# A change to a kernel

A Trainium2 kernel in raw Bass. Each change is traced through the code before it is run; then its result is given, and at the end why.

## The inputs

From the reference program:

~~~python
kernel_name = 'mk_gps_d1_gnn_r32_6f88d7'
~~~

The reference program's inputs, by name, type and shape:

~~~text
x: float32 [625, 256]
src: int32 [20625]
dst: int32 [20625]
edge_attr_64: float32 [20625, 64]
L0_gnn_Wn: float32 [3, 256, 256]
L0_gnn_bn: float32 [3, 256]
L0_gnn_We: float32 [3, 64, 256]
L0_gnn_be: float32 [3, 256]
L0_gnn_Wc: float32 [3, 512, 256]
L0_gnn_bc: float32 [3, 256]
L0_gnn_gamma: float32 [3, 256]
L0_gnn_beta: float32 [3, 256]
L0_mix_t: float32 [4]
L0_mix_w_qkv: float32 [256, 384]
L0_mix_mem_kv: float32 [2, 4, 32, 4]
L0_mix_w_out: float32 [128, 256]
L0_mix_b_out: float32 [256]
L0_mix_g_out: float32 [256]
L0_mix_g_pre: float32 [256]
L0_ffn_w1s: float32 [255, 256]
L0_ffn_b1s: float32 [255]
L0_ffn_w2s: float32 [255, 256, 256]
L0_ffn_b2s: float32 [255, 256]
~~~

## The kernel

This version passes the check below. Parts that the changes do not touch are left out, as marked.

~~~python
import numpy as np
import concourse.bass as bass
from concourse import mybir
from contextlib import ExitStack
F32 = mybir.dt.float32
BF16 = mybir.dt.bfloat16
F16 = mybir.dt.float16
I32 = mybir.dt.int32
ALU = mybir.AluOpType
ACT = mybir.ActivationFunctionType
AX = mybir.AxisListType
N = 625
D = 256
TP = 128
NT = 5
R = NT * TP
LAST = N - 4 * TP
DE = 64
EP = 125
EB = 2 * EP
NB = 83
EG = 6
NG = -(-NB // EG)
HR = 7
ED = 3
WX = 11
# ... lines 27 to 31 left out
NL = 3
H, DH, MEM = 4, 32, 4
HID = H * DH
LEVELS = 8
NODES = 2 ** LEVELS - 1
LEAVES = 2 ** (LEVELS - 1)
WIN = 64
# ... lines 39 to 52 stand in the diff
TOP_V = (NW - 1) * WIN * 1025
TOP_PE = (RING - 1) * 4096 + (NW - 1) * D
TOP_E = 4095 * 4097
class Chain:
    def __init__(self, eng, sem):
        self.eng, self.sem, self.n = eng, sem, 0
# ... lines 59 to 61 left out
    def wait(self):
        self.eng.wait_ge(self.sem, self.n)
def rows(i):
    return TP if i < NT - 1 else LAST
def graph_layer(nc, x, src, dst, edge, Wn, bn, We, be, Wc, bc, gamma, beta, w_qkv, mem_kv, w_out, b_out, g_out,
                g_pre, w1s, b1s, w2s, b2s, out):
    ctx = ExitStack()
    with ctx:
        def sem(name):
            return ctx.enter_context(nc.semaphore(name))
        def sb(name, shape, dt=F32):
            return ctx.enter_context(nc.sbuf_tensor(name, shape, dt))
        def part(region, at, p, *dims):
            n = int(np.prod(dims))
            names = "abcd"[:len(dims)]
            flat = region[0:p, at:at + n]
            if len(dims) == 1:
                return flat
            return flat.rearrange(f"p ({' '.join(names)}) -> p {' '.join(names)}", **dict(zip(names, dims)))
        def part16(region, at, p, dt, *dims):
            n = int(np.prod(dims))
            names = "abcd"[:len(dims)]
            flat = region[0:p, at:at + n // 2].bitcast(dt)
            if len(dims) == 1:
                return flat
            return flat.rearrange(f"p ({' '.join(names)}) -> p {' '.join(names)}", **dict(zip(names, dims)))
        xin = sb("xin", [128, NT, D])
        acc = sb("acc", [128, NT, D])
# ... lines 90 to 100 left out
        ones_b = sb("ones_b", [128, 128], BF16)
        zeros_b = sb("zeros_b", [128, 512], BF16)
        below = sb("below", [128, 128], BF16)
        iota = sb("iota", [128, R], F16)
        row0 = sb("row0", [128, 1])
        kk = sb("kk", [128, U])
        bound = sb("bound", [128, 1])
        twice = sb("twice", [128, 1])
# ... lines 109 to 124 left out
        rv = sb("rv", [128, 2, NT])
        rstd = sb("rstd", [128, NT])
# ... lines 127 to 130 left out
        colp = sb("colp", [128, NT, LEVELS, 3], BF16)
        colr = sb("colr", [128, NT, LEVELS])
# ... lines 133 to 145 stand in the diff
        reg_w = sb("reg_w", [128, 5440])
        W12 = part(reg_w, 0, 128, 2, NL, 2 * D)
        hT = part(reg_w, 3072, 128, 2, R)
# ... lines 149 to 182 left out
        key_o = part(reg_q, 2992, EP, NB, 2)
        AT = part(reg_q, 0, 128, NT, R)
        sq = part(reg_q, 7680, 128, NT, D)
        z2 = part(reg_q, 3200, 128, NT, D)
        xhat = part(reg_q, 4480, 128, NT, D)
# ... lines 188 to 226 stand in the diff
        os_ = part(reg_q, 7680, 128, NT, D)
        fin = part(reg_q, 8960, 128, NT, D)
        ps = ctx.enter_context(nc.psum_tensor("ps", [128, 8, 512], F32))
        ps_flat = ps[:, :, :].rearrange("p b c -> p (b c)")
        in_idx, in_x, in_vec, in_we, in_bc, in_wq, in_mkv, in_wo, in_w1s, in_late = (
            sem(n) for n in ("in_idx", "in_x", "in_vec", "in_we", "in_bc", "in_wq", "in_mkv", "in_wo", "in_w1s",
# ... lines 233 to 245 stand in the diff
            "p_wnT", "s_wnT", "p_raug", "s_raug", "p_w12", "s_w12"))
        var_r, s_rstd, xn_ready, p_xnT, s_hT, wq_ready = (sem(n) for n in (
            "var_r", "s_rstd", "xn_ready", "p_xnT", "s_hT", "wq_ready"))
        ss_ready, s_nrm, s16_ready, p_qkv, s_qkv = (sem(n) for n in ("ss_ready", "s_nrm", "s16_ready", "p_qkv", "s_qkv"))
        p_att, v_mkv, v_km, v_sub, s_exp = (sem(n) for n in ("p_att", "v_mkv", "v_km", "v_sub", "s_exp"))
# ... lines 251 to 255 left out
        edges_end, w_keys, w_hot, w_done = (sem(n) for n in ("edges_end", "w_keys", "w_hot", "w_done"))
        E_tail, E_ready, heads_ready, p_rc, rc_ready, at_ready, ET_ones, ET_ready = (sem(n) for n in (
            "E_tail", "E_ready", "heads_ready", "p_rc", "rc_ready", "at_ready", "ET_ones", "ET_ready"))
        l_z2, l_z2e, l_y, l_st, l_r, l_sq, l_xh, l_t, l_hT = (sem(n) for n in (
# ... lines 260 to 269 stand in the diff
            "p_sort", "s_sort", "p_rows", "s_rows", "p_spread", "spread_read", "xs_ready"))
        lhs_full, used, lhs2_full, used2, cleared, added = (sem(n) for n in (
            "lhs_full", "used", "lhs2_full", "used2", "cleared", "added"))
# ... lines 273 to 279 stand in the diff
            _, values = nc.values_load_multi_w_load_instructions(
                ap, engines=[engine], min_val=0, max_val=top,
                skip_runtime_bounds_check_because="tables of columns that are clamped where they are made")
            return values
        def within(value, top):
            return nc.s_assert_within(value, 0, top,
                                      skip_runtime_bounds_check_because="fields of packed tables, clamped where they are made")
        block = ctx.enter_context(nc.Block())
        def edge_group(e, g):
            to, sem_ = raw[:, g % ED, :].rearrange("p (b c) -> p b c", b=EG), in_ed[g % ED]
            n = len(blocks(g)) - (g == NG - 1)
            frm = edge[g * EG * EB:(g * EG + n) * EB, :].rearrange("(b p c) f -> p b (c f)", p=EP, c=2)
# ... lines 292 to 300 left out
        def _(e):
            for j, v in ((1, dst), (0, src)):
                cut = (NB - 1) * EB
# ... lines 304 to 320 left out
            e.dma_start(gamma_b[:, :], gamma[NL - 1].partition_broadcast(128)).then_inc(in_late, 16)
            e.dma_start(beta_b[:, :], beta[NL - 1].partition_broadcast(128)).then_inc(in_late, 16)
            e.dma_start(b1_b[:, :], b1s.partition_broadcast(128)).then_inc(in_late, 16)
            e.dma_start(b2t[:, 0, :], b2s[0:128, :]).then_inc(in_late, 16)
            e.dma_start(b2t[0:127, 1, :], b2s[128:NODES, :]).then_inc(in_late, 16)
            e.dma_start(w_root[:, :, :], w2s[0].rearrange("(k p) d -> p k d", p=128)).then_inc(in_late, 16)
# ... lines 327 to 346 stand in the diff
                e.wait_ge(fin_ready, i + 1)
# ... lines 348 to 353 left out
        def _(e):
# ... lines 355 to 369 left out
            e.iota(iota[:, :], [[1, R]], base=0, channel_multiplier=0,
                   allow_small_or_imprecise_dtypes=True).then_inc(made, 1)
            c(e.memset(below[:, :], 1.0))
            c.wait()
            e.affine_select(out=below[:, :], in_=below[:, :], compare_op=ALU.is_gt, fill=0.0, base=0,
                            pattern=[[1, 128]], channel_multiplier=-1).then_inc(made, 1)
# ... lines 376 to 384 stand in the diff
                else:
                    ins.then_inc(made, 1)
            e.memset(ones_b[:, :], 1.0).then_inc(made, 1)
            e.memset(zeros_b[:, :], 0.0).then_inc(made, 1)
            c(e.memset(bd, 0.0))
            c.wait()
            for h in range(H):
# ... lines 392 to 395 left out
                else:
                    ins.then_inc(made, 1)
# ... lines 398 to 403 stand in the diff
            e.wait_ge(acc_ready, 1)
            c(e.memset(sel, 1.0))
# ... lines 406 to 422 left out
            for i in range(NT):
                e.wait_ge(l_xh, (NL - 1) * NT + i + 1)
                c(e.tensor_tensor(y[:, i, :], xhat[:, i, :], gamma_b[:, :], ALU.mult))
# ... lines 426 to 460 stand in the diff
            e.dma_start(xin[:, 0:NT - 1, :], x[0:4 * TP, :].rearrange("(t p) d -> p t d", p=TP)).then_inc(in_x, 16)
# ... lines 462 to 545 left out
            for l in range(NL):
# ... lines 547 to 558 left out
                for i in range(NT):
                    e.wait_ge(l_r, l * NT + i + 1)
                    e.activation(rstd[:, i:i + 1], rv[:, 1, i:i + 1], ACT.Sqrt).then_inc(l_sq, 1)
                    if i >= 2 and l < NL - 1:
                        relu(i - 2)
# ... lines 564 to 580 stand in the diff
            e.activation(gw[:, :, 0:NODES], gw[:, :, 0:NODES], ACT.Gelu).then_inc(s_gw, 1)
            e.wait_ge(s_gw, 1)
            e.wait_ge(p_root, 1)
            for i in range(NT):
                e.activation(root[:, i, :], ps[:, 5 + i // 2, (i % 2) * D:(i % 2 + 1) * D], ACT.Copy,
# ... lines 586 to 599 stand in the diff
                e.copy(xsT[:, k, c0:c1], ps[:, (0, 1, 2, 7)[m], 0:c1 - c0]).then_inc(s_sort, 1)
# ... lines 601 to 603 left out
            c(e.copy(leaf_rows[:, 0:512], ps[0:3 * LEVELS, 5, :]))
# ... lines 605 to 619 stand in the diff
        def _(e):
# ... lines 621 to 881 left out
            e.wait_ge(in_late, 96)
# ... lines 883 to 901 stand in the diff
            e.wait_ge(path_ready, 1)
            c(e.tensor_tensor(rb, leafm, iota[:, 0:LEAVES].unsqueeze(1).broadcast_to([128, NT, LEAVES]), ALU.mult))
            c.wait()
            c(e.tensor_reduce(out=cols[:, :, 0], in_=rb, axis=AX.X, op=ALU.add))
            c.wait()
# ... lines 907 to 914 stand in the diff
            c(e.tensor_reduce(out=rank_low[:, :], in_=rb, axis=AX.X, op=ALU.add))
            e.wait_ge(p_rk, 1)
# ... lines 917 to 922 left out
            e.tensor_tensor(rank[:, :], rank[:, :], rank_low[:, :], ALU.add).then_inc(v_rank, 1)
# ... lines 924 to 931 stand in the diff
            c.wait()
            c(e.tensor_tensor(colr[:, :, :], cols[:, :, :], colp[:, :, :, 0], ALU.subtract))
            c.wait()
# ... lines 935 to 974 stand in the diff
            c(e.tensor_scalar(slotf, slotf, RING - 1, 12, ALU.bitwise_and, ALU.logical_shift_left))
            c.wait()
            e.tensor_tensor(tab_pe[:, :], tab_pe[:, :], slotf, ALU.add).then_inc(tabs_u, 1)
            e.wait_ge(s_gwT, NT)
# ... lines 979 to 981 left out
            e.wait_ge(spread_read, 2)
            e.wait_ge(s_sort, 4)
            e.wait_ge(tabs_u, TABS["addresses"])
            c.wait()
# ... lines 986 to 1009 stand in the diff
                    if u % RU == 0:
                        offs = registers(tab_v[0:1, u:min(u + RU, U)], mybir.EngineType.DVE, TOP_V)
# ... lines 1012 to 1022 stand in the diff
                        level_rows(l + 1, 1)
                    if k == 3 and l == LEVELS - 1:
# ... lines 1025 to 1042 stand in the diff
                e.tensor_tensor(fin[:, i, :], ps[:, (5, 6, 7, 0, 1)[i], 0:D], acc[:, i, :], ALU.add).then_inc(fin_ready, 1)
        @block.tensor
        def _(e):
            def mm(to, lhsT, rhs, start, stop):
                return e.matmul(to, lhsT, rhs, start=start, stop=stop, skip_group_check=True)
# ... lines 1048 to 1252 left out
            for i in range(NT):
# ... lines 1254 to 1258 left out
                ins.then_inc(p_lg, 1)
            e.wait_ge(in_late, 96)
            for i in range(NT):
                for k in range(2):
# ... lines 1263 to 1268 stand in the diff
                to = ps[:, 3, i * LEAVES:(i + 1) * LEAVES] if i < 4 else ps[:, 4, 0:LEAVES]
                for j in range(i):
# ... lines 1271 to 1287 stand in the diff
                mm(to, gwT[:, 0, i * TP:(i + 1) * TP], b2t[:, 0, :], True, False)
                mm(to, gwT[0:127, 1, i * TP:(i + 1) * TP], b2t[0:127, 1, :], False, True).then_inc(p_b2, 1)
            def sort_tokens(m):
                k, (c0, c1) = m // 2, HALF[m % 2]
                for q in range(3):
                    for i in range(NT):
                        ins = mm(ps[:, (0, 1, 2, 7)[m], 0:c1 - c0], xp[:, q, i, k::2], Pm[:, i, c0:c1],
# ... lines 1295 to 1306 stand in the diff
                             Pm[:, i, c0:c1], i == 0, i == NT - 1)
            ins.then_inc(p_rows, 1)
            e.wait_ge(v_pre, 1)
            sort_tokens(2)
            sort_tokens(3)
            e.wait_ge(tabs_u, TABS["steps"])
            e.wait_ge(v_rank, 1)
            mm(ps[:, 4, 128:128 + 2 * U], ones_b[0:NW - 1, :], cmp.rearrange("p f u -> p (f u)"), True, True
# ... lines 1315 to 1328 stand in the diff
            for b in range(3):
                mm(ps[:, b, :], zeros_b[:, 0:128], zeros_b[:, :], True, True)
            e.wait_ge(spread_read, 2)
# ... lines 1332 to 1334 left out
            for l in SORTED:
                for k in range(UNITS[l]):
# ... lines 1337 to 1339 left out
                    if k == 1 and l < LEVELS - 1:
# ... lines 1341 to 1350 stand in the diff
                        if b < 2:
                            e.wait_ge(spread_read, 3 + b)
                    e.wait_ge(lhs_full, u + 1)
                    at_w = within(at[u % RU] & 4095, (NW - 1) * D)
                    at_n = within(at[u % RU] >> 12, RING - 1) * (2 * D)
                    for h in range(2):
# ... lines 1357 to 1363 stand in the diff
                    if second:
# ... lines 1365 to 1372 left out
            def unsort(i, w):
                ins = mm(ps[:, (5, 6, 7, 0, 1)[i], 0:D], PmT[:, w, i * TP:(i + 1) * TP], os_[:, w, :], w == 0, w == NT - 1)
# ... lines 1375 to 1381 stand in the diff
                    unsort(i, w)
# ... lines 1383 to 1400 left out
~~~

## The check

Each version is built for the chip and then run in the instruction-level simulator with its race detector on. The run must end, and the outputs must be finite and agree with the reference within bounds. A version can fail by a data race, a semaphore race, a deadlock, NaN or inf, wrong values, a read of memory that it has not written, or a refusal by the build. The simulator fills memory that was never written with NaN and refuses most reads of bytes that still belong to an earlier tile.

## Change 1, to the kernel above

~~~diff
--- before.py
+++ after.py
@@ -39,14 +39,19 @@
 NW = 10
 RING = 64
 PAIRS = RING // 2
-EARLY = PAIRS // 2
+EARLY = 25
+NS = 16
+HEAD = 8
 NLHS = 5
 RU = 12
 EPS_LN = 1e-5
 EPS_NORM = 1e-12
-SORTED = range(1, LEVELS)
-UNITS = [0] + [2 ** (l - 1) + NW - 1 for l in SORTED]
+SORTED = range(2, LEVELS)
+FIXED = [[n for n in range(2 ** l) if n < HEAD or n % 2] if l in SORTED else [] for l in range(LEVELS)]
+MOVED = [2 ** l - len(FIXED[l]) for l in range(LEVELS)]
+UNITS = [MOVED[l] + NW - 1 if l in SORTED else 0 for l in range(LEVELS)]
 BASE = [sum(UNITS[:l]) for l in range(LEVELS + 1)]
+BASE2 = [sum(len(f) for f in FIXED[:l]) for l in range(LEVELS + 1)]
 U = BASE[-1]
 COLS = [slice(BASE[l], BASE[l + 1]) for l in range(LEVELS)]
 HALF = ((0, 512), (512, R))
@@ -133,13 +138,14 @@
         rank_low = sb("rank_low", [128, NT])
         rank = sb("rank", [128, NT])
         rowid = sb("rowid", [128, NT])
-        Fw = sb("Fw", [NW - 1, LEVELS + 1])
+        Fw = sb("Fw", [NW - 1, LEVELS])
+        Mw = sb("Mw", [NW - 1, LEVELS])
         Ow = sb("Ow", [NW - 1, LEVELS])
         Hw = sb("Hw", [NW - 1, LEVELS])
         nid = sb("nid", [128, U])
         tab_pe = sb("tab_pe", [1, U], I32)
         tab_v = sb("tab_v", [1, U], I32)
-        reg = sb("reg", [128, 25768 + 11740])
+        reg = sb("reg", [128, 25768 + 11800])
         reg_r = reg[:, 0:25768]
         reg_q = reg[:, 25768:]
         reg_m = sb("reg_m", [128, 1218])
@@ -188,39 +194,41 @@
         y = part(reg_q, 5760, 128, NT, D)
         ET = part(reg_q, 7680, 66, R)
         rc_row = part(reg_q, 8320, 128, R)
-        heads = part(reg_r, 17040, 128, 6, WX - 1, NT)
-        xf = part(reg_q, 10240, 128, NT, D)
-        logit = part(reg_q, 0, 128, NT, 256)
-        gw = part(reg_q, 1280, 128, NT, 256)
-        path = part(reg_q, 3200, 128, NT, 256)
-        root = part(reg_q, 4480, 128, NT, D)
-        xp = part16(reg_r, 17040, 128, BF16, 3, NT, D)
-        Pm = part16(reg_r, 18960, 128, BF16, NT, R)
-        rb = part(reg_r, 20560, 128, NT, LEAVES)
-        leafb = part16(reg_r, 21200, 128, BF16, NT, LEAVES)
-        under = part16(reg_r, 21520, 128, BF16, NT, LEAVES)
-        Gw = part(reg_r, 21840, NW - 1, LEAVES)
-        cmp = part16(reg_r, 22352, NW - 1, BF16, 2, U)
-        pre_i = reg_r[0:1, 22750:22750 + LEAVES].bitcast(I32)
-        pos = part(reg_r, 23488, 128, NT, 256)
+        heads = part(reg_w, 5120, 128, 6, WX - 1, NT)
+        xf = part(reg_q, 0, 128, NT, D)
+        rb = part(reg_q, 0, 128, NT, LEAVES)
+        leafb = part16(reg_q, 640, 128, BF16, NT, LEAVES)
+        under = part16(reg_q, 960, 128, BF16, NT, LEAVES)
+        rest = part(reg_q, 1280, 128, NT, D)
+        path = part(reg_q, 1280, 128, NT, 256)
+        gw = part(reg_q, 2560, 128, NT, 256)
+        logit = part(reg_q, 3840, 128, NT, 256)
+        side = part16(reg_q, 5120, 128, BF16, NT, 256, 2)
+        kid = part(reg_q, 3840, 128, NT, 2, D)
+        xp = part16(reg_q, 7000, 128, BF16, 3, NT, D)
+        Pm = part16(reg_q, 8920, 128, BF16, NT, R)
+        root = part(reg_q, 10520, 128, NT, D)
+        Gw = part(reg_w, 4420, NW - 1, LEAVES)
+        cmp = part16(reg_w, 4550, NW - 1, BF16, 2, U)
+        pre_i = reg_w[0:1, 4710:4710 + LEAVES].bitcast(I32)
+        pre = part(reg_w, 4840, 128, LEAVES)
         xin_flat = xin[:, :, :].rearrange("p t d -> p (t d)")
         sel = xin_flat[0:3 * LEVELS, 0:512].bitcast(BF16).rearrange("p (q r) -> p q r", q=LEVELS)
         first = part(xin_flat, 512, 1, U)
         gwT = part(reg_w, 0, 128, 2, R)
         xsT = part(reg_w, 1280, 128, 2, R)
         leaf_rows = reg_w[0:3 * LEVELS, 2560:2880].bitcast(BF16)
-        win = part(reg_r, 24768, 128, U)
-        pre = part(reg_r, 25050, 128, LEAVES)
         slotf = reg_m[0:1, 640:640 + U].bitcast(I32)
+        gate = part(reg_m, 900, 128, NT, 2)
         ring = part(reg, 0, 128, PAIRS, 2 * 2 * D)
         ring_flat = reg[:, 0:RING * 2 * D]
-        nleaf = reg_q[:, 7000:7000 + R].bitcast(I32)
+        nleaf = reg_m[:, 0:R].bitcast(I32)
         nrow = reg_w[:, 0:2 * R].bitcast(I32)
-        xs = [part(reg_q, 7680 + b * 2 * R, 128, 2, R) for b in range(2)]
-        lhs = part(reg_q, 10240, 128, NLHS, 2, WIN)
-        lhs2 = part(reg_q, 10240 + NLHS * 2 * WIN, 128, NLHS, 2, WIN)
-        acc2 = reg_w[64:128, 2880:2880 + NW * D]
-        second = xin_flat[64:128, 0:2 * D].rearrange("p (b d) -> p b d", b=2)
+        xs = [part(reg_q, 7000 + b * 2 * R, 128, 2, R) for b in range(2)]
+        lhs = part(reg_q, 9560, 128, NLHS, 2, WIN)
+        lhs2 = part(reg_q, 9560 + NLHS * 2 * WIN, 128, NLHS, 2, WIN)
+        acc2 = part(reg_w, 2880, 128, NW * D // 2)
+        second = part(reg_w, 4160, 128, 2, D // 2)
         rank_row = part(reg_m, 0, 128, R)
         rdiag = part(xin_flat, 640, 128, NT, TP)
         PmT = part(reg, 0, 128, NT, R)
@@ -233,13 +241,13 @@
                              "in_late"))
         in_w = [sem(f"in_w{l}") for l in range(NL)]
         in_ed = [sem(f"in_ed{b}") for b in range(ED)]
-        in_ring = [sem(f"in_ring{b}") for b in range(EARLY)]
+        in_ring = [sem(f"in_ring{b}") for b in range(NS)]
         s_out = sem("stored")
         v_chain, s_chain, g_chain = sem("v_chain"), sem("s_chain"), sem("g_chain")
         x_pad, made = sem("x_pad"), sem("made")
         MADE = {n: i + 1 for i, n in enumerate((
             "ident", "lhs", "e65", "ones", "thr", "iota", "below", "row0", "kk", "ones_b", "zeros_b", "bd",
-            "er_ones"))}
+            "er_ones", "rowid"))}
         idx_ready, p_idx, idx_T, tabs_e = sem("idx_ready"), sem("p_idx"), sem("idx_T"), sem("tabs_e")
         p_vec, lhs_cols, p_we, s_we = sem("p_vec"), sem("lhs_cols"), sem("p_we"), sem("s_we")
         p_wnT, s_wnT, p_raug, s_raug, p_w12, s_w12 = (sem(n) for n in (
@@ -260,10 +268,11 @@
             "l_z2", "l_z2e", "l_y", "l_st", "l_r", "l_sq", "l_xh", "l_t", "l_hT"))
         g_y, x1_ready = sem("g_y"), sem("x1_ready")
         x_cut, x_rest = sem("x_cut"), sem("x_rest")
-        p_lg, lg_ready, s_gw, path_ready, g_gw, p_root, s_root, g_acc = (sem(n) for n in (
-            "p_lg", "lg_ready", "s_gw", "path_ready", "g_gw", "p_root", "s_root", "g_acc"))
-        s_leafb, under_ready, p_pre, v_pre, p_rk, v_rank, v_Pm, p_gwT, s_gwT, p_b2, s_b2 = (sem(n) for n in (
-            "s_leafb", "under_ready", "p_pre", "v_pre", "p_rk", "v_rank", "v_Pm", "p_gwT", "s_gwT", "p_b2", "s_b2"))
+        p_lg, lg_ready, s_gw, path_ready, v_gw, p_root, s_root, g_acc = (sem(n) for n in (
+            "p_lg", "lg_ready", "s_gw", "path_ready", "v_gw", "p_root", "s_root", "g_acc"))
+        gate_ready, p_kid, s_kid = (sem(n) for n in ("gate_ready", "p_kid", "s_kid"))
+        s_leafb, under_ready, p_pre, v_pre, p_rk, v_rank, v_Pm, p_gwT, s_gwT, p_b2, v_b2 = (sem(n) for n in (
+            "s_leafb", "under_ready", "p_pre", "v_pre", "p_rk", "v_rank", "v_Pm", "p_gwT", "s_gwT", "p_b2", "v_b2"))
         colp_ready, tabs_u, pool_tabs = (sem(n) for n in ("colp_ready", "tabs_u", "pool_tabs"))
         TABS = {n: i + 1 for i, n in enumerate(("steps", "nodes", "addresses"))}
         p_sort, s_sort, p_rows, s_rows, p_spread, spread_read, xs_ready = (sem(n) for n in (
@@ -273,7 +282,12 @@
         rdiag_ready, p_rr, s_rr, g_PmT, os_ready, p_fin, fin_ready = (sem(n) for n in (
             "rdiag_ready", "p_rr", "s_rr", "g_PmT", "os_ready", "p_fin", "fin_ready"))
         def loads_of(p):
-            return (in_ring[p % EARLY], 16 * (p // EARLY + 1))
+            return (in_ring[p % NS], 16 * (p // NS + 1))
+        def last_step(p):
+            l = (p + 1).bit_length()
+            if MOVED[l] == 0:
+                return BASE[l + 1]
+            return BASE[l] + max(p + 1 - 2 ** (l - 1) + 6, HEAD + 1)
         def blocks(g):
             return range(g * EG, min((g + 1) * EG, NB))
         def registers(ap, engine, top):
@@ -327,20 +341,23 @@
             def pair(p):
                 e.dma_start(ring[:, p % PAIRS, :].rearrange("p (n c) -> p n c", n=2),
                             w2s[1 + 2 * p:3 + 2 * p].rearrange("n (p k) d -> p n (k d)", p=128)
-                            ).then_inc(in_ring[p % EARLY], 16)
+                            ).then_inc(in_ring[p % NS], 16)
             e.wait_ge(edges_end, 1)
             e.wait_ge(s_w1T, 1)
             for p in range((NODES - 1) // 2):
                 if p == EARLY:
-                    e.wait_ge(s_sort, 4)
-                    e.wait_ge(s_rows, 1)
-                    e.wait_ge(g_acc, 2)
-                    e.wait_ge(tabs_u, TABS["addresses"])
-                if p >= EARLY:
-                    e.wait_ge(*loads_of(p - EARLY))
-                if p >= PAIRS:
-                    l = (p - PAIRS + 1).bit_length()
-                    e.wait_ge(used, BASE[l] + p - PAIRS + 1 - 2 ** (l - 1) + NW)
+                    e.wait_ge(v_rank, 1)
+                if p == EARLY + 2:
+                    e.wait_ge(colp_ready, 1)
+                    e.wait_ge(s_gwT, NT)
+                if p == EARLY + 3:
+                    e.wait_ge(g_acc, 1)
+                if p == PAIRS:
+                    e.wait_ge(s_kid, NT)
+                if p >= NS:
+                    e.wait_ge(*loads_of(p - NS))
+                if p > PAIRS:
+                    e.wait_ge(used, last_step(p - PAIRS))
                 pair(p)
             out_v = out[0:4 * TP, :].rearrange("(t p) d -> p t d", p=TP)
             for i in range(NT - 1):
@@ -376,9 +393,10 @@
             e.iota(row0[:, :], [[0, 1]], base=0, channel_multiplier=1,
                    allow_small_or_imprecise_dtypes=True).then_inc(made, 1)
             c(e.iota(bound[:, :], [[0, 1]], base=WIN, channel_multiplier=WIN, allow_small_or_imprecise_dtypes=True))
-            c(e.iota(twice[:, :], [[0, 1]], base=2, channel_multiplier=2, allow_small_or_imprecise_dtypes=True))
+            c(e.iota(twice[:, :], [[0, 1]], base=HEAD, channel_multiplier=2, allow_small_or_imprecise_dtypes=True))
+            c(e.memset(Mw[:, :], 0.0))
             for l in SORTED:
-                ins = e.iota(kk[:, COLS[l]], [[2, UNITS[l]]], base=0, channel_multiplier=0,
+                ins = e.iota(kk[:, COLS[l]], [[2, UNITS[l]]], base=HEAD, channel_multiplier=0,
                              allow_small_or_imprecise_dtypes=True)
                 if l < LEVELS - 1:
                     c(ins)
@@ -398,6 +416,12 @@
             e.wait_ge(made, MADE["bd"])
             c(e.memset(er[:, 2 * NB - 1, 0:DE], 0.0))
             e.memset(er[:, :, DE:DE + 1], 1.0).then_inc(made, 1)
+            for w in range(NT):
+                ins = e.tensor_scalar(rowid[:, w:w + 1], row0[:, :], float(w * TP), None, ALU.add)
+                if w < NT - 1:
+                    c(ins)
+                else:
+                    ins.then_inc(made, 1)
             e.wait_ge(xn_ready, NT)
             e.wait_ge(wq_ready, 2)
             e.tensor_tensor(xin[:, :, :], xin[:, :, :], acc[:, :, :], ALU.add).then_inc(g_xx, 1)
@@ -426,35 +450,49 @@
                 c.wait()
                 e.tensor_tensor(y[:, i, :], y[:, i, :], beta_b[:, :], ALU.add).then_inc(g_y, 1)
             e.wait_ge(x1_ready, NT)
-            e.wait_ge(x_cut, 1)
-            e.tensor_tensor(y, xf, xp[:, 0, :, :], ALU.subtract).then_inc(x_rest, 1)
-            e.wait_ge(x_cut, 2)
-            e.wait_ge(x_rest, 1)
-            e.tensor_tensor(xp[:, 2, :, :], y, xp[:, 1, :, :], ALU.subtract).then_inc(x_rest, 1)
-            e.wait_ge(path_ready, 1)
-            e.wait_ge(s_gw, 1)
-            e.wait_ge(s_root, NT)
-            c(e.memset(reg_w[:, 2880:2880 + NW * D], 0.0))
-            e.tensor_tensor(gw[:, :, 0:NODES], gw[:, :, 0:NODES], path[:, :, 0:NODES], ALU.mult).then_inc(g_gw, 1)
-            e.tensor_tensor(acc[:, :, :], acc[:, :, :], root, ALU.add).then_inc(g_acc, 1)
-            e.wait_ge(s_b2, NT)
+            e.wait_ge(xn_ready, 2 * NT)
+            for q, parts in enumerate((slice(0, NT - 1), slice(NT - 1, NT))):
+                e.wait_ge(x_cut, q + 1)
+                e.tensor_tensor(rest[:, parts, :], xf[:, parts, :], xp[:, 0, parts, :], ALU.subtract).then_inc(x_rest, 1)
+            for q, parts in enumerate((slice(0, NT - 1), slice(NT - 1, NT))):
+                e.wait_ge(x_cut, q + 3)
+                e.wait_ge(x_rest, q + 1)
+                e.tensor_tensor(xp[:, 2, parts, :], rest[:, parts, :], xp[:, 1, parts, :], ALU.subtract).then_inc(x_rest, 1)
+            e.wait_ge(p_kid, NT)
+            c(e.memset(acc2, 0.0))
+            e.wait_ge(s_kid, NT)
+            e.wait_ge(v_Pm, NT)
+            for n in range(2):
+                for i in range(NT):
+                    if n:
+                        c.wait()
+                    ins = e.tensor_tensor(acc[:, i, :], acc[:, i, :], kid[:, i, n, :], ALU.add)
+                    if n == 1 and i == NT - 1:
+                        ins.then_inc(g_acc, 1)
+                    else:
+                        c(ins)
             e.wait_ge(g_acc, 1)
-            e.tensor_tensor(acc[:, :, :], acc[:, :, :], root, ALU.add).then_inc(g_acc, 1)
-            for w in range(NT):
-                c(e.tensor_scalar(rowid[:, w:w + 1], row0[:, :], float(w * TP), None, ALU.add))
+            for i in range(NT):
+                e.wait_ge(v_b2, i + 1)
+                c.wait()
+                ins = e.tensor_tensor(acc[:, i, :], acc[:, i, :], root[:, i, :], ALU.add)
+                if i == NT - 1:
+                    ins.then_inc(g_acc, 1)
+                else:
+                    c(ins)
             c.wait()
             e.wait_ge(tabs_u, TABS["addresses"])
-            for b in range(LEAVES - 1):
-                l = (b + 1).bit_length()
-                k = b + 1 - 2 ** (l - 1)
-                u = BASE[l] + k
-                if k % RU == 0:
-                    offs = registers(tab_v[0:1, u:u + min(RU, 2 ** l - 1 - b)], mybir.EngineType.Pool, TOP_V)
-                e.wait_ge(cleared, b + 1)
-                if b >= 1:
-                    e.wait_ge(added, b)
-                to = acc2[:, bass.ds(within(offs[k % RU] >> 10, (NW - 1) * WIN) * (D // WIN), D)]
-                e.tensor_tensor(to, to, second[:, b % 2, :], ALU.add).then_inc(added, 1)
+            for l in SORTED:
+                n = len(FIXED[l])
+                for k in range(n):
+                    b, u = BASE2[l] + k, BASE[l] + k
+                    if k % RU == 0:
+                        offs = registers(tab_v[0:1, u:u + min(RU, n - k)], mybir.EngineType.Pool, TOP_V)
+                    e.wait_ge(cleared, b + 1)
+                    if b >= 1:
+                        e.wait_ge(added, b)
+                    to = acc2[:, bass.ds(within(offs[k % RU] >> 10, (NW - 1) * WIN) * (D // 2 // WIN), D // 2)]
+                    e.tensor_tensor(to, to, second[:, b % 2, :], ALU.add).then_inc(added, 1)
         @block.scalar
         def _(e):
             c = Chain(e, s_chain)
@@ -564,17 +602,25 @@
                 if l < NL - 1:
                     relu(NT - 2)
                     relu(NT - 1)
-            for n, (i0, i1) in enumerate(((0, NT - 1), (NT - 1, NT))):
-                e.wait_ge(l_r, NL * NT + n + 1)
-                e.activation(rstd[:, i0:i1], rv[:, 1, i0:i1], ACT.Sqrt).then_inc(l_sq, 1)
+            def cut(q, n, frm):
+                i0, i1 = (0, NT - 1, NT)[n:n + 2]
+                e.copy(xp[:, q, i0:i1, :], frm[:, i0:i1, :]).then_inc(x_cut, 1)
+            e.wait_ge(l_r, NL * NT + 1)
+            e.activation(rstd[:, 0:NT - 1], rv[:, 1, 0:NT - 1], ACT.Sqrt).then_inc(l_sq, 1)
+            e.wait_ge(xn_ready, 2 * NT - 1)
+            cut(0, 0, xf)
+            e.wait_ge(l_r, NL * NT + 2)
+            e.activation(rstd[:, NT - 1:NT], rv[:, 1, NT - 1:NT], ACT.Sqrt).then_inc(l_sq, 1)
             for i in range(NT):
                 e.wait_ge(p_xnT, NT + i + 1)
                 e.copy(hT[:, :, i * TP:(i + 1) * TP],
                        ps[:, 5 + i % 2, 0:2 * TP].rearrange("p (k t) -> p k t", k=2)).then_inc(s_hT, 1)
             e.wait_ge(xn_ready, 2 * NT)
-            e.copy(xp[:, 0, :, :], xf).then_inc(x_cut, 1)
+            cut(0, 1, xf)
             e.wait_ge(x_rest, 1)
-            e.copy(xp[:, 1, :, :], y).then_inc(x_cut, 1)
+            cut(1, 0, rest)
+            e.wait_ge(x_rest, 2)
+            cut(1, 1, rest)
             e.wait_ge(lg_ready, NT)
             c(e.activation(gw[:, :, 0:NODES], logit[:, :, 0:NODES], ACT.Abs))
             c.wait()
@@ -586,14 +632,16 @@
                              scale=gw[:, i, 0:1]).then_inc(s_root, 1)
             e.wait_ge(path_ready, 1)
             e.copy(leafb, path[:, :, LEAVES - 1:NODES]).then_inc(s_leafb, 1)
+            e.wait_ge(gate_ready, 1)
+            for i in range(NT):
+                e.wait_ge(p_kid, i + 1)
+                c(e.activation(kid[:, i, 0, :], ps[:, (0, 1, 2, 0, 1)[i], 0:D], ACT.Copy, scale=gate[:, i, 0:1]))
+                e.activation(kid[:, i, 1, :], ps[:, (0, 1, 2, 0, 1)[i], D:2 * D], ACT.Copy,
+                             scale=gate[:, i, 1:2]).then_inc(s_kid, 1)
             for i in range(NT):
                 e.wait_ge(p_gwT, i + 1)
                 c(e.copy(gwT[:, 0, i * TP:(i + 1) * TP], ps[:, i % 2, 0:TP]))
                 e.copy(gwT[0:127, 1, i * TP:(i + 1) * TP], ps[0:127, i % 2, TP:2 * TP]).then_inc(s_gwT, 1)
-            e.wait_ge(g_acc, 1)
-            for i in range(NT):
-                e.wait_ge(p_b2, min(i // 2 * 2 + 2, NT))
-                e.copy(root[:, i, :], ps[:, 5 + i // 2, (i % 2) * D:(i % 2 + 1) * D]).then_inc(s_b2, 1)
             def sorted_tokens(m):
                 k, (c0, c1) = m // 2, HALF[m % 2]
                 e.wait_ge(p_sort, m + 1)
@@ -605,15 +653,16 @@
             e.copy(leaf_rows[:, 512:R], ps[0:3 * LEVELS, 6, 0:R - 512]).then_inc(s_rows, 1)
             sorted_tokens(2)
             sorted_tokens(3)
-            for b in range(LEAVES - 1):
+            for b in range(BASE2[-1]):
                 e.wait_ge(used2, b + 1)
                 if b >= 2:
                     e.wait_ge(added, b - 1)
-                e.copy(second[:, b % 2, :], ps[64:128, 5 + b % 2, 0:D]).then_inc(cleared, 1)
-                if b == LEAVES // 2 - 1 + 6:
+                c(e.copy(second[0:64, b % 2, :], ps[64:128, 5 + b % 2, 0:D // 2]))
+                e.copy(second[64:128, b % 2, :], ps[64:128, 5 + b % 2, D // 2:D]).then_inc(cleared, 1)
+                if b == BASE2[LEVELS - 1] + 6:
                     e.wait_ge(p_rr, 1)
                     e.copy(rank_row[:, 0:4 * TP], ps[:, 7, :]).then_inc(s_rr, 1)
-                if b == LEAVES // 2 - 1 + 12:
+                if b == BASE2[LEVELS - 1] + 12:
                     e.wait_ge(p_rr, 2)
                     e.copy(rank_row[:, 4 * TP:], ps[:, 7, 0:TP]).then_inc(s_rr, 1)
         @block.vector
@@ -883,19 +932,20 @@
             for i in range(NT):
                 e.wait_ge(p_lg, i + 1)
                 e.tensor_tensor(logit[:, i, 0:NODES], ps[:, i % 2, 0:NODES], b1_b[:, :], ALU.add).then_inc(lg_ready, 1)
-            e.wait_ge(lg_ready, NT)
-            c(e.tensor_scalar(pos[:, :, 0:NODES], logit[:, :, 0:NODES], 0.0, None, ALU.is_gt))
+                e.wait_ge(lg_ready, i + 1)
+                c(e.tensor_scalar(side[:, i, 0:NODES, 0], logit[:, i, 0:NODES], 0.0, None, ALU.is_le))
+                c(e.tensor_scalar(side[:, i, 0:NODES, 1], logit[:, i, 0:NODES], 0.0, None, ALU.is_gt))
+            e.wait_ge(x_rest, 4)
             c(e.memset(path[:, :, 0:1], 1.0))
+            c.wait()
             for l in range(LEVELS - 1):
                 n = 2 ** l
-                parent = path[:, :, n - 1:2 * n - 1]
-                kids = path[:, :, 2 * n - 1:4 * n - 1].rearrange("p t (k two) -> p t k two", two=2)
-                c.wait()
-                c(e.tensor_tensor(kids[:, :, :, 1], parent, pos[:, :, n - 1:2 * n - 1], ALU.mult))
-                c.wait()
-                ins = e.tensor_tensor(kids[:, :, :, 0], parent, kids[:, :, :, 1], ALU.subtract)
+                ins = e.tensor_tensor(path[:, :, 2 * n - 1:4 * n - 1].rearrange("p t (k two) -> p t k two", two=2),
+                                      path[:, :, n - 1:2 * n - 1].unsqueeze(3).broadcast_to([128, NT, n, 2]),
+                                      side[:, :, n - 1:2 * n - 1, :], ALU.mult)
                 if l < LEVELS - 2:
                     c(ins)
+                    c.wait()
                 else:
                     ins.then_inc(path_ready, 1)
             leafm = path[:, :, LEAVES - 1:NODES]
@@ -907,8 +957,13 @@
             for i in range(NT):
                 e.tensor_scalar(under[:, i, :], iota[:, 0:LEAVES], cols[:, i, 0:1], None,
                                 ALU.is_gt).then_inc(under_ready, 1)
+            e.wait_ge(s_gw, 1)
+            e.tensor_tensor(gate, gw[:, :, 1:3], path[:, :, 1:3], ALU.mult).then_inc(gate_ready, 1)
+            e.wait_ge(gate_ready, 1)
+            e.wait_ge(s_root, NT)
+            e.tensor_tensor(gw[:, :, 0:NODES], gw[:, :, 0:NODES], path[:, :, 0:NODES], ALU.mult).then_inc(v_gw, 1)
             e.wait_ge(p_pre, 1)
-            e.tensor_copy(pre, ps[:, 2, 0:LEAVES]).then_inc(v_pre, 1)
+            e.tensor_copy(pre, ps[:, 7, D:D + LEAVES]).then_inc(v_pre, 1)
             e.wait_ge(v_pre, 1)
             c(e.tensor_tensor(rb, leafm, pre.unsqueeze(1).broadcast_to([128, NT, LEAVES]), ALU.mult))
             c.wait()
@@ -924,8 +979,8 @@
             e.wait_ge(v_rank, 1)
             for i in range(NT):
                 e.tensor_scalar(Pm[:, i, :], iota[:, :], rank[:, i:i + 1], None, ALU.is_equal).then_inc(v_Pm, 1)
-            e.wait_ge(g_gw, 1)
-            for l in SORTED:
+            e.wait_ge(v_gw, 1)
+            for l in range(1, LEVELS):
                 c(e.tensor_reduce(out=cols[:, :, l], in_=gw[:, :, 2 ** l - 1:2 ** (l + 1) - 1], axis=AX.X, op=ALU.add))
             c.wait()
             c(e.tensor_copy(colp[:, :, :, 0], cols[:, :, :]))
@@ -935,40 +990,47 @@
             c(e.tensor_copy(colp[:, :, :, 1], colr[:, :, :]))
             c.wait()
             e.tensor_tensor(colp[:, :, :, 2], colr[:, :, :], colp[:, :, :, 1], ALU.subtract).then_inc(colp_ready, 1)
+            for i in range(NT):
+                e.wait_ge(p_b2, min(i // 2 * 2 + 2, NT))
+                e.tensor_tensor(root[:, i, :], ps[:, 5 + i // 2, (i % 2) * D:(i % 2 + 1) * D], root[:, i, :],
+                                ALU.add).then_inc(v_b2, 1)
             e.wait_ge(made, MADE["kk"])
             e.wait_ge(pool_tabs, 2)
-            c(e.tensor_scalar(Gw, pre[0:NW - 1, :], bound[0:NW - 1, :], 2.0, ALU.is_lt, ALU.mult))
+            c(e.tensor_scalar(Gw, pre[0:NW - 1, :], bound[0:NW - 1, :], None, ALU.is_lt))
             c(e.tensor_scalar(pre_i, pre[0:1, :], float(R - 1), None, ALU.min))
-            c(e.tensor_copy(Fw[:, 1:2], twice[0:NW - 1, :]))
             c.wait()
             for l in SORTED:
-                c(e.tensor_reduce(out=Ow[:, l:l + 1], in_=Gw[:, LEAVES >> l::LEAVES >> (l - 1)], axis=AX.X, op=ALU.add))
-                n = 2 ** (l - 1)
-                c(e.tensor_scalar(tab_v[:, BASE[l]:BASE[l] + n], pre_i[:, LEAVES >> l::LEAVES >> (l - 1)], 960, 10,
+                c(e.tensor_reduce(out=Ow[:, l:l + 1], in_=Gw[:, ::LEAVES >> l], axis=AX.X, op=ALU.add))
+                s, n = LEAVES >> l, min(HEAD, 2 ** l)
+                c(e.tensor_scalar(tab_v[:, BASE[l]:BASE[l] + n], pre_i[:, 0:n * s:s], 960, 10,
                                   ALU.bitwise_and, ALU.logical_shift_left))
-            for l in SORTED:
-                c.wait()
-                c(e.tensor_tensor(Fw[:, l + 1:l + 2], Fw[:, l:l + 1], Ow[:, l:l + 1], ALU.add))
-            c(e.tensor_scalar(Hw[:, 1:], Ow[:, 1:], twice[0:NW - 1, :], None, ALU.add))
-            c.wait()
-            c(e.tensor_tensor(Hw[:, 1:], Hw[:, 1:], Fw[:, 1:LEVELS], ALU.max))
+                if n < len(FIXED[l]):
+                    c(e.tensor_scalar(tab_v[:, BASE[l] + n:BASE[l] + len(FIXED[l])], pre_i[:, (n + 1) * s::2 * s], 960, 10,
+                                      ALU.bitwise_and, ALU.logical_shift_left))
+            c.wait()
+            c(e.tensor_scalar(Mw[:, 4:], Ow[:, 3:LEVELS - 1], float(HEAD // 2), 0.0, ALU.subtract, ALU.max))
+            c(e.tensor_scalar(Hw[:, 2:], Ow[:, 2:], float(HEAD - 1), None, ALU.subtract))
+            c.wait()
+            c(e.tensor_scalar(Fw[:, :], Mw[:, :], 2.0, twice[0:NW - 1, :], ALU.mult, ALU.add))
+            c(e.scalar_tensor_tensor(out=Hw[:, 2:], in0=Mw[:, 2:], scalar=-2.0, in1=Hw[:, 2:], op0=ALU.mult, op1=ALU.add))
+            c.wait()
             for l in SORTED:
                 c(e.tensor_scalar(cmp[:, 0, COLS[l]], kk[0:NW - 1, COLS[l]], Fw[:, l:l + 1], None, ALU.is_ge))
-            c.wait()
             for l in SORTED:
-                ins = e.tensor_scalar(cmp[:, 1, COLS[l]], kk[0:NW - 1, COLS[l]], Hw[:, l:l + 1], None, ALU.is_ge)
+                ins = e.tensor_scalar(cmp[:, 1, COLS[l]], kk[0:NW - 1, COLS[l]], Fw[:, l:l + 1], Hw[:, l:l + 1],
+                                      ALU.is_equal, ALU.mult)
                 if l < LEVELS - 1:
                     c(ins)
                 else:
                     ins.then_inc(tabs_u, 1)
             e.wait_ge(p_pre, 2)
             win, win2 = ps[:, 4, 128:128 + U], ps[:, 4, 128 + U:128 + 2 * U]
-            c(e.tensor_tensor(nid[:, :], kk[:, :], win, ALU.subtract))
+            c(e.scalar_tensor_tensor(out=nid[:, :], in0=win, scalar=-2.0, in1=kk[:, :], op0=ALU.mult, op1=ALU.add))
             c(e.scalar_tensor_tensor(out=tab_v[:, :], in0=win[0:1, :], scalar=float(WIN), in1=tab_v[:, :], op0=ALU.mult,
                                      op1=ALU.add))
             c(e.tensor_scalar(tab_pe[:, :], win[0:1, :], float(D), None, ALU.mult))
             c.wait()
-            e.tensor_tensor(nid[:, :], nid[:, :], win2, ALU.subtract).then_inc(tabs_u, 1)
+            e.tensor_tensor(nid[:, :], nid[:, :], win2, ALU.add).then_inc(tabs_u, 1)
             e.wait_ge(tabs_u, TABS["nodes"])
             c(e.tensor_tensor(slotf, nid[0:1, :], first, ALU.add))
             c.wait()
@@ -986,24 +1048,25 @@
             def level_rows(l, n):
                 c0, c1 = HALF[n]
                 if n == 0:
-                    e.wait_ge(lhs_full, BASE[l - 1])
-                    e.wait_ge(lhs2_full, 2 ** (l - 2) - 1 if l > 1 else 0)
+                    if l > 3:
+                        e.wait_ge(lhs_full, BASE[l - 1])
+                        e.wait_ge(lhs2_full, BASE2[l - 1])
                     c(e.tensor_scalar(nrow[:, l % 2 * R:(l % 2 + 1) * R], nleaf, LEVELS - 1 - l, None,
                                       ALU.logical_shift_right))
-                e.wait_ge(p_spread, 2 * l + n + 1)
+                e.wait_ge(p_spread, 2 * (l - 1) + n + 1)
                 e.tensor_tensor(xs[l % 2][:, :, c0:c1], xsT[:, :, c0:c1],
-                                ps[:, 5 + n if l == 1 else 7, 0:c1 - c0].unsqueeze(1).broadcast_to([128, 2, c1 - c0]),
+                                ps[:, 5 + n if l == 2 else 7, 0:c1 - c0].unsqueeze(1).broadcast_to([128, 2, c1 - c0]),
                                 ALU.mult).then_inc(spread_read, 1)
             def masked(to, l, off, node):
                 nodes = nrow[:, l % 2 * R:(l % 2 + 1) * R]
                 return e.scalar_tensor_tensor(out=to, in0=nodes[:, bass.ds(off, WIN)].unsqueeze(1).broadcast_to([128, 2, WIN]),
                                               scalar=node, in1=xs[l % 2][:, :, bass.ds(off, WIN)], op0=ALU.is_equal,
                                               op1=ALU.mult)
-            e.wait_ge(s_b2, NT)
-            level_rows(1, 0)
-            level_rows(1, 1)
+            e.wait_ge(g_acc, 2)
+            level_rows(2, 0)
+            level_rows(2, 1)
             for l in SORTED:
-                e.wait_ge(spread_read, 2 * l + 2)
+                e.wait_ge(spread_read, 2 * l)
                 c.wait()
                 for k in range(UNITS[l]):
                     u = BASE[l] + k
@@ -1012,11 +1075,11 @@
                     if u >= NLHS:
                         e.wait_ge(used, u - NLHS + 1)
                     masked(lhs[:, u % NLHS, :, :], l, within(offs[u % RU] & 1023, (NW - 1) * WIN), nid[:, u:u + 1]).then_inc(lhs_full, 1)
-                    if k < 2 ** (l - 1):
-                        b = 2 ** (l - 1) - 1 + k
+                    if k < len(FIXED[l]):
+                        b = BASE2[l] + k
                         if b >= NLHS:
                             e.wait_ge(used2, b - NLHS + 1)
-                        masked(lhs2[:, b % NLHS, :, :], l, within(offs[u % RU] >> 10, (NW - 1) * WIN), float(2 * k + 1)).then_inc(lhs2_full, 1)
+                        masked(lhs2[:, b % NLHS, :, :], l, within(offs[u % RU] >> 10, (NW - 1) * WIN), float(FIXED[l][k])).then_inc(lhs2_full, 1)
                     if k == 3 and l < LEVELS - 1:
                         level_rows(l + 1, 0)
                     if k == 6 and l < LEVELS - 1:
@@ -1025,18 +1088,22 @@
                         e.tensor_tensor(rdiag, ident[:, :].unsqueeze(1).broadcast_to([128, NT, TP]),
                                         rank[:, :].unsqueeze(2).broadcast_to([128, NT, TP]), ALU.mult
                                         ).then_inc(rdiag_ready, 1)
-                    if l == LEVELS - 1 and k - (2 ** (l - 1) + 1) in range(NT):
-                        w = k - (2 ** (l - 1) + 1)
+                    if l == LEVELS - 1 and k in range(48, 48 + 4 * NT, 4):
+                        w = (k - 48) // 4
                         e.wait_ge(s_rr, 2)
-                        e.wait_ge(added, 1)
+                        e.wait_ge(made, MADE["rowid"])
+                        e.wait_ge(used, last_step(PAIRS * 3 + 3))
                         e.tensor_scalar(PmT[:, w, :], rank_row, rowid[:, w:w + 1], None, ALU.is_equal).then_inc(g_PmT, 1)
             e.wait_ge(used, U)
-            e.wait_ge(added, LEAVES - 1)
-            for j in range(NT):
+            e.wait_ge(added, BASE2[-1])
+            moved = ps_flat[0:WIN, 0:2 * NT * D].rearrange("p (j h d) -> p j h d", j=NT, h=2)
+            fixed = acc2.rearrange("p (j h d) -> p j h d", j=NT, h=2)
+            for j in (slice(0, 1), slice(1, NT)):
                 for h in range(2):
-                    w = 2 * j + h
-                    e.tensor_tensor(os_[h * WIN:(h + 1) * WIN, j, :], ps_flat[0:WIN, w * D:(w + 1) * D],
-                                    acc2[:, w * D:(w + 1) * D], ALU.add).then_inc(os_ready, 1)
+                    for q in range(2):
+                        cols_q = slice(q * D // 2, (q + 1) * D // 2)
+                        e.tensor_tensor(os_[h * WIN:(h + 1) * WIN, j, cols_q], moved[:, j, h, cols_q],
+                                        fixed[q * WIN:(q + 1) * WIN, j, h, :], ALU.add).then_inc(os_ready, 1)
             e.wait_ge(g_acc, 2)
             for i in range(NT):
                 e.wait_ge(p_fin, i + 1)
@@ -1263,6 +1330,17 @@
                     ins = mm(ps[:, 5 + i // 2, (i % 2) * D:(i % 2 + 1) * D], hT[:, k, i * TP:(i + 1) * TP], w_root[:, k, :],
                              k == 0, k == 1)
             ins.then_inc(p_root, 1)
+            def first_level(tiles):
+                for i in tiles:
+                    if i >= 3:
+                        e.wait_ge(s_kid, i - 2)
+                    for k in range(2):
+                        ins = mm(ps[:, (0, 1, 2, 0, 1)[i], :].rearrange("p (n d) -> p n d", n=2), hT[:, k, i * TP:(i + 1) * TP],
+                                 ring[:, 0, :].rearrange("p (n k d) -> p n k d", n=2, k=2)[:, :, k, :], k == 0, k == 1)
+                    ins.then_inc(p_kid, 1)
+            e.wait_ge(lg_ready, NT)
+            e.wait_ge(*loads_of(0))
+            first_level(range(3))
             e.wait_ge(made, MADE["ones_b"])
             e.wait_ge(s_leafb, 1)
             for i in range(NT):
@@ -1271,17 +1349,20 @@
                     mm(to, ones_b[:, :], leafb[:, j, :], j == 0, False)
                 ins = mm(to, below[:, :], leafb[:, i, :], i == 0, True)
             ins.then_inc(p_rk, 1)
+            first_level(range(3, NT))
+            e.wait_ge(s_root, NT)
             for j in range(NT):
                 e.wait_ge(under_ready, j + 1)
-                ins = mm(ps[:, 2, 0:LEAVES], ones_b[:, :], under[:, j, :], j == 0, j == NT - 1)
+                ins = mm(ps[:, 7, D:D + LEAVES], ones_b[:, :], under[:, j, :], j == 0, j == NT - 1)
             ins.then_inc(p_pre, 1)
-            e.wait_ge(g_gw, 1)
+            e.wait_ge(v_gw, 1)
+            e.wait_ge(s_kid, NT)
             for i in range(NT):
                 if i >= 2:
                     e.wait_ge(s_gwT, i - 1)
                 tr(ps[:, i % 2, 0:TP], gw[:, i, 0:128], 128)
                 tr(ps[0:127, i % 2, TP:2 * TP], gw[:, i, 128:NODES], 128).then_inc(p_gwT, 1)
-            e.wait_ge(s_root, NT)
+            e.wait_ge(v_pre, 1)
             for i in range(NT):
                 e.wait_ge(s_gwT, i + 1)
                 to = ps[:, 5 + i // 2, (i % 2) * D:(i % 2 + 1) * D]
@@ -1295,12 +1376,12 @@
                                  q == 0 and i == 0, q == 2 and i == NT - 1)
                 ins.then_inc(p_sort, 1)
             e.wait_ge(v_Pm, NT)
-            e.wait_ge(x_rest, 2)
+            e.wait_ge(x_rest, 4)
             e.wait_ge(s_gwT, NT)
             sort_tokens(0)
             sort_tokens(1)
             e.wait_ge(colp_ready, 1)
-            e.wait_ge(s_b2, NT)
+            e.wait_ge(v_b2, NT)
             for n, (c0, c1) in enumerate(HALF):
                 for i in range(NT):
                     ins = mm(ps[0:3 * LEVELS, 5 + n, 0:c1 - c0], colp[:, i, :, :].rearrange("p q r -> p (q r)"),
@@ -1315,14 +1396,14 @@
                ).then_inc(p_pre, 1)
             def spread(l, n):
                 c0, c1 = HALF[n]
-                if l >= 2:
-                    e.wait_ge(spread_read, 2 * l + n)
-                mm(ps[:, (3, 5)[l] + n if l < 2 else 7, 0:c1 - c0], sel[:, l, :], leaf_rows[:, c0:c1], True, True
+                if l > 2:
+                    e.wait_ge(spread_read, 2 * (l - 1) + n)
+                mm(ps[:, {0: 3, 2: 5}[l] + n if l <= 2 else 7, 0:c1 - c0], sel[:, l, :], leaf_rows[:, c0:c1], True, True
                    ).then_inc(p_spread, 1)
             e.wait_ge(s_rows, 1)
             e.wait_ge(pool_tabs, 1)
             e.wait_ge(tabs_u, TABS["nodes"])
-            for l in range(2):
+            for l in (0, 2):
                 for n in range(2):
                     spread(l, n)
             e.wait_ge(s_sort, 4)
@@ -1341,10 +1422,12 @@
                         spread(l + 1, 0)
                     if k == 4 and l < LEVELS - 1:
                         spread(l + 1, 1)
-                    second = k < 2 ** (l - 1)
+                    second = k < len(FIXED[l])
+                    node = [min(HEAD + 2 * j, 2 ** l - 1) if MOVED[l] else 2 ** l - 1 for j in (k - 1, k)]
+                    for p in range(node[0] // 2 + 1 if k else 0, node[1] // 2 + 1):
+                        e.wait_ge(*loads_of(2 ** (l - 1) - 1 + p))
                     if second:
-                        b = 2 ** (l - 1) - 1 + k
-                        e.wait_ge(*loads_of(b))
+                        b = BASE2[l] + k
                         e.wait_ge(lhs2_full, b + 1)
                         if b >= 2:
                             e.wait_ge(cleared, b - 1)
@@ -1357,7 +1440,7 @@
                         ins = mm(ps_flat[0:WIN, bass.ds(at_w, D)], lhs[:, u % NLHS, h, :],
                                  ring_flat[:, bass.ds(at_n + h * D, D)], False, False)
                         if second:
-                            at_b = (b % PAIRS) * 4 * D + (2 + h) * D
+                            at_b = (2 ** l - 2 + FIXED[l][k]) % RING * 2 * D + h * D
                             ins2 = mm(ps[64:128, 5 + b % 2, 0:D], lhs2[:, b % NLHS, h, :], ring_flat[:, at_b:at_b + D],
                                       h == 0, h == 1)
                     ins.then_inc(used, 1)
@@ -1375,7 +1458,7 @@
                 if w == NT - 1:
                     ins.then_inc(p_fin, 1)
             for w in range(NT):
-                e.wait_ge(os_ready, 2 * w + 2)
+                e.wait_ge(os_ready, 8 if w else 4)
                 if w == 1:
                     unsort(NT - 1, 0)
                 for i in range(NT if w else NT - 1):
~~~

### Trace

1. Hunks in order.
- Constants: `EARLY = 25`, `NS = 16`, `HEAD = 8`, `SORTED` from 2, new `FIXED`/`MOVED`/`UNITS`/`BASE2`.
- Buffers: `Mw` is new, `reg` grows by 60 columns, and `reg_q`/`reg_w`/`reg_m` are laid out again (`kid`, `side`, `gate`, `rest`, `acc2`, `second`).
- Semaphores: `in_ring` 16, `MADE["rowid"]`, `v_gw`, `gate_ready`, `p_kid`, `s_kid`, `v_b2`.
- SP loader: new waits and `last_step`.
- Pool: early `rowid`, split `x_rest`, `kid` sums, `FIXED` loop.
- ACT: split cuts, `kid` evacuation from banks 0-2, `second` in two halves.
- DVE: `side`/`path`, `gate`, `v_b2`, tables, level loop, `os_`.
- PE: `first_level` in banks 0-2, prefix in bank 7, load waits, `at_b`.

2. Table sizes. `FIXED` lengths for levels 2..7 are 4, 8, 12, 20, 36, 68. `MOVED` is 0, 0, 4, 12, 28, 60, so `UNITS` is 9, 9, 13, 21, 37, 69 and U = 158. Every `FIXED` length is within its `UNITS`. `ps[:, 4, 128:128 + 2 * U]` ends at column 444, inside the bank. `cmp` takes 158 words, 4550..4708, and `pre_i` begins at 4710. These fit.

3. Does the table arithmetic select the right node? At kk == Fw = 8+2M+2w the window count is w+1, so nid = kk-2(w+1)+(O-7-2M) = O-1, the last node that starts before the boundary. Elsewhere nid = 8+2(k-win), an even moved node. M = max(O[l-1]-4, 0) counts the even nodes from 8 on. At level 7, k=0, M=0 gives window 1 and node O-1 of at most 7. The selection holds.

4. Does the ring release a slot too early? `used` is attached to the `lhs` matmul, before that step's last `lhs2` matmul, so a fixed read needs one further step. Pair 99 holds local nodes 72 and 73. Node 72 can be used at k=41, and node 73 is fixed at k=40. `last_step(99)` is BASE[7]+42, which covers both. Head pairs give at least BASE+9, past fixed k=7 and straddle k=8. Levels 2 and 3 use the whole level. The release is late enough.

5. Can loader and PE block each other? Level 7, k=0 needs pairs up to 63+4=67; pair 67 needs `last_step(35)` = BASE[6]+10. At k=28 it needs pair 95, which needs `last_step(63)` = BASE[7]+9, already reached. At k=68 the node clamps to 127 and no pair is added. Pair 32 needs `s_kid` 5, whose inputs are pair 0 and the logits. No cycle appears.

6. Do early loads overwrite live data? Pair 25 starts at column 25600 and covers `reg_q` 0..856, after `v_rank`, when `rb` and `leafb` have been read. Pair 26 covers 856..1880 (`under`, `path`); `v_gw`'s multiply precedes `v_rank` on VectorE, and `p_pre` was waited. Pair 27 reaches `gw` after `colp_ready` and `s_gwT` 5. Pair 28 reaches 2904..3928 and touches `kid` after `g_acc` 1. Earlier tenants of `reg_r` above 16384 are in left-out lines.

7. Other aliases. `kid` 3840..6400 lies over `logit` and `side`. ACT writes it after `gate_ready`, which follows `path_ready` and `s_gw`, so both are dead. `path` over `rest` waits `x_rest` 4. `acc2` and `second` lie over `hT` 3072..4352; Pool's memset waits `p_kid` 5, after the last `hT` matmul. `nrow` over `gwT`, and `lhs2` over `root`, wait `g_acc` 2. `rank_row` over `nleaf` is written after a level 7 `used2`, later than the last `nleaf` read at level 6. `PmT` waits for pair 99's release. Those are ordered.

8. PSUM banks. `first_level` tiles 0..2 follow `lg_ready` 5; tile 3 reuses bank 0 after `s_kid` 1 and tile 4 bank 1 after `s_kid` 2. The `gwT` transposes wait `s_kid` 5. Bank 7's prefix waits `s_root` 5, and b2 waits `v_pre`. VectorE reads bank 5 after `p_b2` 2, while PE is on bank 6. The Trainium skill's PSUM page asks for guarding by bank × quadrant; these waits do that.

9. `second` comes from two ACT copies, and only the later one increments `cleared`. The Trainium skill's PSUM page calls the ScalarE queue strict FIFO. The write halves go to partitions 0..63 and 64..127, matching `acc2`'s halves and `fixed[q * WIN:...]` in the `os_` loop. The layout is consistent.

10. Are the operands of `first_level` the same contraction? It multiplies `hT[:, k, tile]` by `ring[:, 0, :].rearrange("p (n k d) -> p n k d", n=2, k=2)[:, :, k, :]`. The loader fills the ring with `w2s[...].rearrange("n (p k) d -> p n (k d)", p=128)`, so partition p, half k holds weight row 2p+k. The sorted path agrees with that by transposing `xp[:, q, i, k::2]`, features k, k+2, and so on.

11. What order has `hT`? The same `hT[:, k, ...]` multiplies `w_root[:, k, :]`, loaded by `w2s[0].rearrange("(k p) d -> p k d", p=128)`, row 128k+p. That passing product fixes `hT[p, k]` as feature 128k+p. Trip k=0, p=1: `hT` gives feature 1, and the ring gives row 2. Trip k=0, p=127: feature 127 against row 254. Trip k=1, p=0: feature 128 against row 1. Only p=0, k=0 and p=127, k=1 agree. The TensorE page defines the product as `lhsT.T @ rhs`, contracting equal partitions, so the product itself does not repair it.

12. Does this reach the output? ACT scales the result by `gate` into `kid`, Pool adds both nodes into `acc`, and `fin` adds `acc`. Level 1 has left `SORTED`, so nothing else supplies it. Each token's selected level-1 node contributes a product with permuted features: finite, unrelated to the correct one, and not a rounding effect.

13. Weighing. The printed waits order the new aliases and banks, and no cycle or illegal operand was found; left-out tenants of `reg_w`, `reg_m` and `reg_r` leave some chance of an earlier race. The mismatch of 2p+k with 128k+p is certain on every schedule. The forecast is a completed run with wrong finite values.

Verdict before the run: it gives wrong values (chance of passing: 4 in 100).

### Result

The version failed with a data race.

~~~text
RaceCondition: Single-core race (core 0)
WRITE(reg) without proper synchronization with prior op READ(reg) which is DVE instruction #235, but this WRITE is only synchronized with DVE instructions through #234.
Prior Instruction I-4228 : DVE TensorScalarPtr wait:S[g_y]>=5 out=[dt.float32@acc_set+1024:[[1280, 128], [1, 256]]] in=[dt.float32@reg_set+32552:[[37568, 128], [1, 256]], 0, dt.float32@acc_set+1024:[[1280, 128], [1, 256]]] op0=AluOpType.max reverse0=False op1=AluOpType.add reverse1=False apply_transpose=False is_tensor_scalar_addr=False is_scalar_tensor_tensor=True is_tensor_tensor_scan=False negate_second_output=False  update:S[x1_ready]++1
Current Instruction I-3059 : ACT TensorCopy wait:S[xn_ready]>=9 out=[dt.bfloat16@reg_set+65536:[[75136, 128], [1, 1024]]] in=[dt.float32@reg_set+25768:[[37568, 128], [1, 1024]]]  update:S[x_cut]++1
~~~

## Trying a fix

The blocked WRITE is ACT's `cut(0, 0, xf)`. Its bf16 start 65536 is float column 32768, `reg_q` 7000, the start of `xp`. The prior READ, DVE #235, takes `y[:, 4, :]` from 32552, `reg_q` 6784 to 7040, and increments `x1_ready`. The change moved `xp` to 7000, so 40 columns overlap `y`. The new cut waits only for `xn_ready` 9, which orders DVE through #234. With `xp` and `y` left where they are, the repair must order it after the fifth `x1_ready`; this also covers Pool's write behind `g_y` 5. A wait needs no extra SBUF. Later cuts follow on ACT. Steps 10 to 12 found a second fault: `first_level` pairs feature 128k+p with row 2p+k. Pair 0 serves only level 1, so its load can use the order of `hT`.

~~~diff
--- before.py
+++ after.py
@@ -340,7 +340,11 @@
             e.dma_start(w_root[:, :, :], w2s[0].rearrange("(k p) d -> p k d", p=128)).then_inc(in_late, 16)
             def pair(p):
-                e.dma_start(ring[:, p % PAIRS, :].rearrange("p (n c) -> p n c", n=2),
-                            w2s[1 + 2 * p:3 + 2 * p].rearrange("n (p k) d -> p n (k d)", p=128)
-                            ).then_inc(in_ring[p % NS], 16)
+                if p == 0:
+                    to = ring[:, 0, :].rearrange("p (m d) -> p m d", m=4)
+                    frm = w2s[1:3].rearrange("n c d -> (n c) d").rearrange("(m p) d -> p m d", p=128)
+                else:
+                    to = ring[:, p % PAIRS, :].rearrange("p (n c) -> p n c", n=2)
+                    frm = w2s[1 + 2 * p:3 + 2 * p].rearrange("n (p k) d -> p n (k d)", p=128)
+                e.dma_start(to, frm).then_inc(in_ring[p % NS], 16)
             e.wait_ge(edges_end, 1)
             e.wait_ge(s_w1T, 1)
@@ -609,4 +613,5 @@
             e.activation(rstd[:, 0:NT - 1], rv[:, 1, 0:NT - 1], ACT.Sqrt).then_inc(l_sq, 1)
             e.wait_ge(xn_ready, 2 * NT - 1)
+            e.wait_ge(x1_ready, NT)
             cut(0, 0, xf)
             e.wait_ge(l_r, NL * NT + 2)
~~~

The wait puts both accesses of the last `y` tile before the first cut. The fifth `x1_ready` needs Pool's `g_y` 5, not this cut, so no cycle is expected. Pair 0 keeps its slot, 1024 columns and increment of 16, with m = 2n+k giving row 128k+p of each node. The remaining risk is a race that the first stop hid, likely over earlier tenants of `reg_r` or `reg_w` in left-out lines; a pass is somewhat more likely than not. Chance of passing: 62 in 100.

The patched version passed the check.

The run confirms the two hunks together; neither was tested alone, and the patched version was not run on a chip. The wait cures the race, since both accesses of the shared words now precede the first cut. It gives up the overlap of that cut with VectorE's `x1_ready` update of the last tile; the cut still starts before the last tile's normalisation. Moving `xp` past 7040 is another place to mend, with `Pm` and `root` behind it moved too and `reg` made 40 columns wider, since `root` already ends at the last column of `reg_q`; that was not run.

## Why change 1 failed

Two names that share bytes need an order between the last use of one and the first write of the other, on whichever engines these run. The rule comes from the message and from the Trainium skill's overview, which calls unsynced access to the same memory a real hazard between engines. In the passing kernel `xp` stood at `reg_r` 17040, apart from `y`, and its first copy waited for `xn_ready` 2 * NT.

A chip could be harmed: the read may see bf16 data in the last tile, or Pool's write of `y` may spoil `xp`.

The second fault, which the trace found, has the rule that both operands of a matmul must hold the same contraction index in each partition. Before the change the sorted path supplied level 1, and it matched the ring's order through `k::2`.

The trace in hindsight. Steps 6 and 7 went wrong by omission. They tested aliases but never set the moved `xp` against the unmoved `y`, and step 13 then said "the printed waits order the new aliases". Step 7 did set moved names against unmoved ones such as `hT` and `rank_row`. The line `y = part(reg_q, 5760, 128, NT, D)` and the new first cut's `e.wait_ge(xn_ready, 2 * NT - 1)`, one tile short of the old wait, were both printed.

The layout fault of steps 10 to 12 is supported by the code, and the patched version does not have it, since pair 0 is loaded there in the order of `hT`. No run of it alone is shown. It was ranked first because it is certain in value, but the race detector stopped the run at the earlier conflict. The counts in steps 2 to 5 recount correctly.

To carry over. When a change moves a buffer into a shared region or relaxes the wait before its first write, compare its word range with every name in that region, moved or not, and ask whether the wait covers the last read and the last write of each one that it overlaps.
